# A change to a kernel

A Trainium2 kernel in Tile for eight cores. Each change is traced through the code before it is run; then its result is given, and at the end why.

## The inputs

From the reference program:

~~~python
kernel_name = 'mk_recurrent_d2_jaxref_r8_580015'
~~~

The reference program's inputs, by name, type and shape, before any split over the cores:

~~~text
L0_attn_x: bfloat16 [8, 512, 128]
L0_attn_Wq: bfloat16 [128, 1024]
L0_attn_Wk: bfloat16 [128, 1024]
L0_attn_Wv: bfloat16 [128, 1024]
L0_attn_pre_proj: bfloat16 [16, 16]
L0_attn_post_proj: bfloat16 [16, 16]
L0_attn_mem_k: bfloat16 [16, 16, 64]
L0_attn_mem_v: bfloat16 [16, 16, 64]
L0_attn_Wo: bfloat16 [1024, 128]
L0_attn_bo: bfloat16 [128]
L0_ffn_W1: bfloat16 [8, 128, 256]
L0_ffn_b1: bfloat16 [8, 256]
L0_ffn_W3: bfloat16 [8, 128, 256]
L0_ffn_b3: bfloat16 [8, 256]
L0_ffn_W2: bfloat16 [8, 256, 128]
L0_ffn_b2: bfloat16 [8, 128]
L0_ffn_Wg: bfloat16 [128, 8]
L0_ffn_bg: bfloat16 [8]
L0_ffn_Wf: bfloat16 [128, 128]
L0_ffn_bf: bfloat16 [128]
L1_attn_norm_w: bfloat16 [128]
L1_attn_norm_b: bfloat16 [128]
L1_attn_qkv_w: bfloat16 [384, 128]
L1_attn_qkv_b: bfloat16 [384]
L1_attn_proj_w: bfloat16 [128, 128]
L1_attn_proj_b: bfloat16 [128]
L1_ffn_Wr: bfloat16 [128, 8]
L1_ffn_W1: bfloat16 [8, 128, 512]
L1_ffn_b1: bfloat16 [8, 512]
L1_ffn_W2: bfloat16 [8, 512, 128]
L1_ffn_b2: bfloat16 [8, 128]
~~~

## The kernel

This version passes the check below. Parts that the changes do not touch are left out, as marked.

~~~python
import concourse.bass as bass
from concourse import mybir
F32 = mybir.dt.float32
F16 = mybir.dt.float16
BF = mybir.dt.bfloat16
ALU = mybir.AluOpType
ACT = mybir.ActivationFunctionType
AX = mybir.AxisListType
ALL = ("core_a", "core_b", "hbm")
SC = 1024.0
EPS = 1e-5
def input_shard_spec():
    return {
        "L0_attn_x": (ALL, None, None),
    }
def kernel(tc, ins, outs):
    nc = tc.nc
    ins = {k: v[:] for k, v in ins.items()}
    out = outs[0]
    pid = nc.scalar.partition_id()
    V, S, G, T = nc.vector, nc.scalar, nc.gpsimd, nc.tensor
    with tc.sbuf_pool(name="cst", bufs=1) as cst, tc.sbuf_pool(name="wrk", bufs=2) as wrk, tc.psum_pool(
        name="ps", bufs=1
    ) as ps, tc.manual_schedule():
        def big(dt=F32, n=512):
            return ps.tile([128, n], dt, name="big", tag="big", bufs=4)
        def pt(dt=F32, n=512):
            return ps.tile([128, n], dt, name="pt", tag="pt", bufs=3)
        def acc():
            return ps.tile([128, 512], F32, name="acc", tag="acc", bufs=1)
        def C(shape, dt, name, tag=None):
            return cst.tile(shape, dt, name=name, tag=tag or name)
# ... lines 33 to 45 left out
        rows = C([64, 128], BF, "rows")
        brow = C([1, 128 * 3 + 8 + 384 + 1024], BF, "brow")
        o_bo, o_bf, o_pb, o_bg, o_qkv, o_b2 = 0, 128, 256, 384, 392, 776
        b2l0 = C([8, 128], BF, "b2l0")
        b1l1 = C([8, 512], BF, "b1l1")
# ... lines 51 to 54 left out
        w1b = C([128, 8, 512], BF, "w1b", "sh_w1b")
# ... lines 56 to 75 left out
        for x, nm in enumerate(("L0_attn_mem_k", "L0_attn_mem_v")):
# ... lines 77 to 79 left out
        ld(out=pf[:, 1], in_=ins["L0_attn_post_proj"])
        ld(out=rows[32:33], in_=ins["L1_attn_norm_w"].unsqueeze(0))
        ld(out=rows[33:34], in_=ins["L1_attn_norm_b"].unsqueeze(0))
        ld(out=rows[34:37], in_=ins["L1_attn_qkv_b"].rearrange("(r p) -> r p", p=128))
        ld(out=brow[:, o_bo : o_bo + 128], in_=ins["L0_attn_bo"].unsqueeze(0))
        ld(out=brow[:, o_bf : o_bf + 128], in_=ins["L0_ffn_bf"].unsqueeze(0))
        ld(out=wf[:], in_=ins["L0_ffn_Wf"])
        ld(out=qkvw[:], in_=ins["L1_attn_qkv_w"].rearrange("(r p) c -> p r c", p=128))
        ld(out=projw[:], in_=ins["L1_attn_proj_w"])
        ld(out=brow[:, o_pb : o_pb + 128], in_=ins["L1_attn_proj_b"].unsqueeze(0))
        ld(out=brow[:, o_qkv : o_qkv + 384], in_=ins["L1_attn_qkv_b"].unsqueeze(0))
        ld(out=wr[:], in_=ins["L1_ffn_Wr"])
        ld(out=brow[:, o_b2 : o_b2 + 1024], in_=ins["L1_ffn_b2"].rearrange("e c -> (e c)").unsqueeze(0))
        ld(out=b1l1[:], in_=ins["L1_ffn_b1"])
        for e in range(8):
            ld(out=w2b[:, e], in_=ins["L1_ffn_W2"][e].rearrange("(k p) o -> p k o", p=128))
        ident = C([128, 128], F32, "ident")
        identb = C([128, 128], BF, "identb")
        identh = C([128, 128], F16, "identh")
        identk = C([128, 128], F16, "identk")
        cmask = C([128, 128], F16, "cmask")
        ones = C([128, 128], BF, "ones")
        ones32 = C([1, 128], F32, "ones32")
        ltri = C([128, 128], BF, "ltri")
        iota = C([128, 80], F32, "iota")
        mhalf = C([128, 8], F32, "mhalf")
        sel64 = C([16, 16, 64], BF, "sel64")
        sel16 = C([16, 16, 16], BF, "sel16")
        sel80 = C([8, 8, 80], BF, "sel80")
        mask16 = C([128, 16], F32, "mask16")
        bd = C([128, 2, 8, 2, 16], BF, "bd")
        V.memset(mhalf[:], -0.5)
        G.memset(ident[:], 0.0)
        G.affine_select(
            out=ident[:], in_=ident[:], pattern=[[-1, 128]], compare_op=ALU.not_equal, fill=1.0, base=0, channel_multiplier=1
        )
        V.memset(ones[:], 1.0)
        V.memset(ones32[:], 1.0)
        V.memset(bd[:], 0.0)
        V.tensor_copy(identb[:], ident[:])
        V.tensor_copy(sel64[:], ident[0:16, 0:16].unsqueeze(2).to_broadcast([16, 16, 64]))
        S.preload_act_table(ACT.Exp)
        G.tensor_copy(sel16[:], ident[0:16, 0:16].unsqueeze(2).to_broadcast([16, 16, 16]))
        G.tensor_copy(identh[:], ident[:])
        V.tensor_scalar(identk[:], ident[:], 1024.0, None, op0=ALU.mult)
        G.memset(ltri[:], 1.0)
        G.affine_select(
# ... lines 127 to 129 left out
        def norm_stats(src, dst):
            st = wrk.tile([128, 6], F32, name="bnst", bufs=4)
            V.bn_stats(st[:], src)
            return lambda: V.bn_aggr(dst, st[:])
        mv = C([128, 4, 2], F32, "mv")
        ag = [norm_stats(x_sb[:, b], mv[:, b]) for b in range(4)]
# ... lines 136 to 142 left out
        def warm(k, rhs, ps_):
            for _ in range(k):
                T.matmul(ps_[:], ones[:], rhs, start=True, stop=True)
# ... lines 146 to 153 left out
        wqT = C([128, 8, 128], F32, "wqT")
# ... lines 155 to 181 left out
        wqkT = C([128, 256], F32, "wqkT")
# ... lines 183 to 229 left out
        def fold_scale():
            m = big()
            for c in range(8):
                sl = sel64[:, 2 * c : 2 * c + 2].rearrange("p a b -> p (a b)")
                T.matmul(m[:, c * 2 : c * 2 + 2], sl, pre_o[:], start=True, stop=True)
                T.matmul(m[:, 16 + c * 2 : 18 + c * 2], sl, postT_o[:], start=True, stop=True)
            V.tensor_scalar(preP[:], m[:, 0:16].rearrange("p (c o) -> p c o", o=2), SC * 0.125, None, op0=ALU.mult)
            V.tensor_copy(postP[:], m[:, 16:32].rearrange("p (c o) -> p c o", o=2))
        def fold_wk(c0):
            sl = slice(c0, c0 + 4)
            V.tensor_tensor(
                wks[:, sl],
                tk_[:, c0 * 128 : c0 * 128 + 512].rearrange("p (c a) -> p c a", a=128).unsqueeze(2).to_broadcast([128, 4, 2, 128]),
                preP[:, sl].unsqueeze(3).to_broadcast([128, 4, 2, 128]),
                op=ALU.mult,
            )
# ... lines 246 to 275 left out
        def memory():
# ... lines 277 to 305 left out
            yield
            V.tensor_scalar(pp2[:, 0], m[:, 0:32].rearrange("p (g k) -> p g k", g=2), SC * 0.125, None, op0=ALU.mult)
            V.tensor_copy(pp2[:, 1], m[:, 32:64].rearrange("p (g k) -> p g k", g=2))
            S.copy(tk[:], p[:, 0:256].rearrange("p (g a) -> p g a", g=2))
            S.copy(zv[:], p[:, 256:512].rearrange("p (g a) -> p g a", g=2))
            yield
            for g in range(2):
                for w, kr in enumerate((kronk, kronv)):
                    G.tensor_tensor(
                        kr[:, g],
                        pp2[:, w, g].unsqueeze(2).to_broadcast([128, 16, 16]),
                        mask16[:].unsqueeze(1).to_broadcast([128, 16, 16]),
                        op=ALU.mult,
                    )
                yield
# ... lines 321 to 327 left out
                    T.matmul(p[:, 256 + q * 128 : 384 + q * 128], kronv[:, g, 8 * q : 8 * q + 8].rearrange("p k m -> p (k m)"), zv[:, g], start=(g == 0), stop=(g == 1))
            yield
            S.copy(rh[:].rearrange("p k m -> p (k m)"), p[:, 0:256])
            S.copy(vm[:], p[:, 256:512].rearrange("p (g a) -> p g a", g=2))
            V.tensor_tensor(rl[:].rearrange("p k m -> p (k m)"), p[:, 0:256], rh[:].rearrange("p k m -> p (k m)"), op=ALU.subtract)
        bg = []
        def run_bg(k):
            for gen in list(bg[:k]):
                try:
                    next(gen)
                except StopIteration:
                    bg.remove(gen)
        yh = C([128, 16, 512], F16, "yh")
        yl = C([128, 16, 512], F16, "yl")
        cat = {}
        def y_one(k):
            p = big()
            r, o = k // 2, (k % 2) * 128
            mh, ml = every[:, r, o : o + 128], every[:, r, 256 + o : 384 + o]
            T.matmul(p[:], mh, xh[:], start=True, stop=False)
            T.matmul(p[:], mh, xl[:], start=False, stop=False)
            T.matmul(p[:], ml, xh[:], start=False, stop=True)
            S.copy(yh[:, k], p[:])
            V.tensor_tensor(yl[:, k], p[:], yh[:, k], op=ALU.subtract)
        def mem_d(b):
            p = pt()
            ib = slice(b * 128, b * 128 + 128)
            rhf, rlf = rh[:].rearrange("p k m -> p (k m)"), rl[:].rearrange("p k m -> p (k m)")
            T.matmul(p[:, 0:256], xh[:, ib], rhf, start=True, stop=False)
            T.matmul(p[:, 0:256], xh[:, ib], rlf, start=False, stop=False)
            T.matmul(p[:, 0:256], xl[:, ib], rhf, start=False, stop=True)
            cat[b] = wrk.tile([128, 16, 32], F32, name="cat", bufs=2)
            S.copy(cat[b][:, :, 8:24], p[:, 0:256].rearrange("p (k m) -> p k m", m=16))
        fold_scale()
        t = big(BF, 1024)
        T.transpose(t[:, 0:32], rows[0:32], identb[0:32, 0:32])
        V.tensor_copy(cols[:, 0:32], t[:, 0:32])
        fold_wk(0)
        with tc.collective(replica_groups=[list(range(8))], shared_outs=[every[:]], sems=1) as cc:
# ... lines 367 to 371 left out
            def ffn_silu(i):
                hs[i] = wrk.tile([128, 512], F16, name="hs", tag="aT", bufs=6)
                S.activation(hs[i][:], t1s[i][:], ACT.Silu)
            def ffn_out(e):
                y = pt()
                for b in range(4):
                    bs = slice(b * 128, b * 128 + 128)
                    for k in range(2):
                        T.matmul(y[:, bs], hs[2 * e + k][:, bs], w2[:, 2 * e + k], start=(k == 0), stop=(k == 1))
                yw[e] = wrk.tile([128, 4, 128], F16, name="yw", tag="dg", bufs=3)
                V.tensor_tensor(
                    yw[e][:], y[:].rearrange("p (b o) -> p b o", b=4), w0[:, :, e : e + 1].to_broadcast([128, 4, 128]), op=ALU.mult
                )
            def ffn_mix(e):
                for b in range(4):
                    T.matmul(mx_ps[:, b * 128 : b * 128 + 128], yw[e][:, b], identh[:], start=False, stop=(e == 7), skip_group_check=True)
            bg = [gates(), fold()]
            for i in range(16):
# ... lines 390 to 393 left out
                t1 = t1s[i] = wrk.tile([128, 512], F32, name="t1", bufs=4)
# ... lines 395 to 424 left out
            y_one(3)
            S.copy(mixT[:], mx_ps[:])
        ld(out=w1b[:], in_=ins["L1_ffn_W1"].rearrange("e c h -> c e h"))
        u = C([128, 4, 16, 128], F16, "u")
        def u_quarter(jb, q):
            p = pt()
            T.matmul(p[:], xh[:, jb * 128 : jb * 128 + 128], every[:, 2 * q : 2 * q + 2, 512:768], start=True, stop=True)
            S.copy(u[:, jb, 4 * q : 4 * q + 4].rearrange("p h c -> p (h c)"), p[:])
        x1 = C([128, 4, 128], F32, "x1", "xn32")
        x1p = C([128, 4, 128], F32, "x1p")
        xn1h = C([128, 4, 128], F16, "xn1h")
        xnT16 = C([128, 512], F16, "xnT16")
        hnT16 = C([128, 512], F16, "hnT16")
        qk = C([128, 4, 256], F32, "qk", "sh_qk")
        sel1 = C([128, 4, 8], BF, "sel1")
        D1 = C([128, 4, 8, 80], F16, "D1", "sh_d1")
        CT = C([80, 8, 512], F16, "CT", "sh_ct")
        wr32 = C([128, 8], F32, "wr32")
        qkb32 = C([1, 256], F32, "qkb32")
        g0 = C([128, 4, 128], F32, "g0")
        def setup_bg():
            p = pt()
            for b in range(4):
                o = p[:, b * 128 : b * 128 + 128]
                T.matmul(o, mixT[:, b * 128 : b * 128 + 128], wf[:], start=True, stop=False)
                T.matmul(o, ones[0:1, :], brow[:, o_bf : o_bf + 128], start=False, stop=True)
            yield
            th = C([128, 4, 128], F32, "th0")
            pv = p[:].rearrange("p (b c) -> p b c", b=4)
            S.activation(th[:], pv, ACT.Tanh, scale=0.5)
            yield
            V.scalar_tensor_tensor(g0[:], th[:], 1.0, pv, op0=ALU.add, op1=ALU.mult)
            yield
            t = pt(BF, 1024)
            T.transpose(t[:, 0:32], rows[32:64], identb[32:64, 32:64])
            for r in range(2):
                T.transpose(t[:, 128 + 128 * r : 256 + 128 * r], qkvw[:, r], identb[:])
            T.transpose(t[:, 384:512], projw[:], identb[:])
            yield
            S.copy(wqkT[:], t[:, 128:384])
            S.copy(projT[:], t[:, 384:512])
            V.tensor_copy(cols[:, 32:64], t[:, 0:32])
            yield
            G.tensor_copy(bvc[:], cols[:, 36:37])
            G.tensor_copy(sel80[:, 0:4], ident[0:8, 0:4].unsqueeze(2).to_broadcast([8, 4, 80]))
            yield
            G.tensor_copy(wr32[:], wr[:])
            G.tensor_copy(sel80[:, 4:8], ident[0:8, 4:8].unsqueeze(2).to_broadcast([8, 4, 80]))
            yield
            G.tensor_copy(qkb32[:], brow[:, o_qkv : o_qkv + 256])
            yield
            for q in range(4):
                u_quarter(1, q)
                yield
        def u_bg(jb):
            for q in range(4):
                u_quarter(jb, q)
                yield
        def layer1_block(b, s_ps):
            bs = slice(b * 128, b * 128 + 128)
            tmp = wrk.tile([128, 128], F32, name="l1tmp")
            V.scalar_tensor_tensor(tmp[:], s_ps, 0.5, g0[:, b], op0=ALU.mult, op1=ALU.mult)
            V.tensor_tensor(x1[:, b], tmp[:], x_sb[:, b], op=ALU.add)
            for j in range(4):
                ld(out=x1p[32 * b : 32 * b + 32, j], in_=x1[j:128:4, b])
            yield
            mv1 = wrk.tile([128, 2], F32, name="mv1")
            norm_stats(x1[:, b], mv1[:])()
            yield
            ve = wrk.tile([128, 2], F32, name="ve")
            V.tensor_scalar(ve[:, 0:1], mv1[:, 1:2], EPS, None, op0=ALU.add)
            yield
            rc = wrk.tile([128, 1], F32, name="rc")
            V.reciprocal(rc[:], ve[:, 0:1])
            yield
            V.tensor_scalar(ve[:, 1:2], mv1[:, 1:2], rc[:], EPS, op0=ALU.mult, op1=ALU.add)
            rr = wrk.tile([128, 2], F32, name="rr")
            G.tensor_tensor(rr[:], ve[:], mhalf[:, 0:2], op=ALU.pow)
            yield
            last = b == 3
            xn1 = wrk.tile([128, 128], F32, name="xn1")
            V.tensor_scalar(xn1[:], x1[:, b], mv1[:, 0:1], rr[:, 0:1], op0=ALU.subtract, op1=ALU.mult)
            xn2 = wrk.tile([128, 128], F32, name="xn2")
            S.activation(xn2[:], xn1[:], ACT.Copy, scale=rr[:, 1:2])
            G.tensor_copy(xn1h[:, b], xn1[:])
            yield
            m = pt()
            T.transpose(m[:, 0:128], xn1[:], ident[:])
            m2 = pt()
            T.transpose(m2[:, 0:128], xn2[:], ident[:])
            if last:
                warm(1, xh[:], fin["wt"])
            yield
            xnT = wrk.tile([128, 128], F32, name="xnT")
            if last:
                V.tensor_copy(xnT[:], m[:, 0:128])
            else:
                S.copy(xnT[:], m[:, 0:128])
            hnT = wrk.tile([128, 128], F32, name="hnT")
            S.activation(hnT[:], m2[:, 0:128], ACT.Identity, scale=cols[:, 32:33], bias=cols[:, 33:34])
            G.tensor_copy(xnT16[:, bs], xnT[:])
            G.tensor_copy(hnT16[:, bs], hnT[:])
            yield
            m = pt()
            T.matmul(m[:, 0:8], xnT[:], wr32[:], start=True, stop=True)
            if last:
                warm(2, xh[:], fin["wt"])
            if not last:
                mq = pt()
                T.matmul(mq[:, 0:256], hnT[:], wqkT[:], start=True, stop=False)
                T.matmul(mq[:, 0:256], ones32[:], qkb32[:], start=False, stop=True)
            yield
            lgp = m[:, 0:8]
            gm = wrk.tile([128, 8], F32, name="gm")
            V.max(gm[:], lgp)
            V.tensor_scalar(sel1[:, b], lgp, gm[:, 1:2], None, op0=ALU.is_ge)
            ng = wrk.tile([128, 1], F32, name="ng")
            V.tensor_scalar(ng[:], gm[:, 0:1], -1.0, None, op0=ALU.mult)
            ge = wrk.tile([128, 8], F32, name="ge")
            gs = wrk.tile([128, 1], F32, name="gs")
            S.activation(ge[:], lgp, ACT.Exp, bias=ng[:], accum_out=gs[:])
            if not last:
                S.copy(qk[:, b], mq[:, 0:256])
            yield
            m = pt()
            for bb in range(b):
                T.matmul(m[:, 0:8], ones[:], sel1[:, bb], start=(bb == 0), stop=False)
            T.matmul(m[:, 0:8], ltri[:], sel1[:, b], start=(b == 0), stop=True)
            if last:
                warm(3, xh[:], fin["wt"])
            yield
            po = wrk.tile([128, 8], F32, name="po")
            V.scalar_tensor_tensor(po[:], sel1[:, b], -4096.0, m[:, 0:8], op0=ALU.mult, op1=ALU.add)
            yield
            for e4 in (0, 4):
                V.tensor_tensor(
                    D1[:, b, e4 : e4 + 4],
                    po[:, e4 : e4 + 4].unsqueeze(2).to_broadcast([128, 4, 80]),
                    iota[:].unsqueeze(1).to_broadcast([128, 4, 80]),
                    op=ALU.is_equal,
                )
            if last:
                dispatch(3)
                fin["hnT"] = hnT
            yield
            V.reciprocal(gs[:], gs[:])
            yield
            p1 = wrk.tile([128, 8], F32, name="p1")
            V.tensor_scalar(p1[:], ge[:], gs[:], None, op0=ALU.mult)
            dp = wrk.tile([128, 8, 80], F16, name="dp")
            for q in range(4):
                yield
                G.tensor_tensor(
                    dp[:, 2 * q : 2 * q + 2],
                    D1[:, b, 2 * q : 2 * q + 2],
                    p1[:, 2 * q : 2 * q + 2].unsqueeze(2).to_broadcast([128, 2, 80]),
                    op=ALU.mult,
                )
            if last:
                fin["dp"] = dp
                return
            yield
            ct_block(b, dp)
            yield
        def ct_block(b, dp):
            mt = pt(F16, 1024)
            for e in range(8):
                T.transpose(mt[0:80, e * 128 : e * 128 + 128], dp[:, e], identh[:])
            S.copy(CT[:, :, b * 128 : b * 128 + 128], mt[0:80, :].rearrange("p (e t) -> p e t", e=8))
        fin = {}
        def dispatch(b):
            f = D1[:, b].rearrange("p e s -> p (e s)")
            for half in range(2):
                T.matmul(
                    fin["bp"][half][:, 0:320], xn1h[:, b], f[:, 320 * half : 320 * half + 320], start=(b == 0), stop=(b == 3)
                )
        se = sel80[:].rearrange("p e s -> p (e s)")
        def hidden_bias(k, half):
            hp = big()
            T.matmul(
                hp[:, 0:320],
                b1l1[:, k * 128 : k * 128 + 128],
                se[:, 320 * half : 320 * half + 320],
                start=True,
                stop=True,
                skip_group_check=True,
            )
            return hp
        def pre_tail():
            fin["sm"] = pt()
            for b in range(3):
                T.matmul(fin["sm"][:, 0:128], qk[:, b, 0:128], qk[:, b, 128:256], start=(b == 0), stop=False)
            yield
            fin["bp"] = [big(), big()]
            for b in range(3):
                dispatch(b)
            yield
            fin["hp"] = [hidden_bias(0, 0), hidden_bias(0, 1)]
            fin["wt"] = acc()
            warm(4, xh[:], fin["wt"])
            yield
        PER = (4, 2, 1, 1)
        steps = [(b, h) for b in range(4) for h in range(0, 16, PER[b])]
        NS = len(steps)
# ... lines 629 to 634 left out
        plan = {}
        def at(step, phase, f):
            plan.setdefault((step, phase), []).append(f)
        def flush(step, phase):
            for f in plan.pop((step, phase), []):
                f()
        def emit_d(n):
            b, h0 = steps[n]
            W = 128 * (b + 1)
            ib = slice(b * 128, b * 128 + 128)
            dt_ = dof[n] = big()
            for i in range(PER[b]):
                d = dt_[:, i * W : i * W + W]
                h = h0 + i
                T.matmul(d, yh[:, h, ib], xh[:, 0:W], start=True, stop=False, skip_group_check=True)
                T.matmul(d, yh[:, h, ib], xl[:, 0:W], start=False, stop=False, skip_group_check=True)
                T.matmul(d, yl[:, h, ib], xh[:, 0:W], start=False, stop=False, skip_group_check=True)
# ... lines 652 to 654 left out
        def emit_top(n):
            b, h0 = steps[n]
            W = 128 * (b + 1)
            P = PER[b]
            ct = cat[b]
            for h in range(h0, h0 + P):
                V.max(ct[:, h, 24:32], ct[:, h, 0:24])
            nb_ = wrk.tile([128, P], F32, name=f"nb{P}", bufs=4)
            G.tensor_scalar(nb_[:], ct[:, h0 : h0 + P, 24], -1.0 / SC, None, op0=ALU.mult)
            def exp():
                e16 = etile[n] = wrk.tile([128, 512], F16, name="e16", bufs=3)
                for i in range(P):
                    S.activation(e16[:, i * W : i * W + W], dof[n][:, i * W : i * W + W], ACT.Exp, bias=nb_[:, i : i + 1], scale=1.0 / SC)
            at(n + 1, "exp", exp)
            at(n + 2, "mask", lambda: emit_mask(n))
            if h0 + P in ends[b]:
                emit_group(n, ends[b][h0 + P])
        def emit_mask(n):
            b, h0 = steps[n]
            W = 128 * (b + 1)
            if h0 % 4 == 0:
                atile[b, h0 // 4] = wrk.tile([128, 4, 512], F16, name="A", bufs=3)
            A = atile[b, h0 // 4]
# ... lines 678 to 688 left out
        def emit_group(n0, gn):
# ... lines 690 to 693 left out
            te = wrk.tile([128, 4, 24], F32, name="te", bufs=5)[:, 0:gn]
            den = wrk.tile([128, 4], F32, name="den", bufs=6)[:, 0:gn]
            dg = wrk.tile([128, 4, 128], F16, name="dg", tag="dg", bufs=3)
            mk = wrk.tile([128, 4, 16], F32, name="mk", bufs=5)[:, 0:gn]
            if h % 8 == 0:
                amt[b, h // 8] = wrk.tile([128, 8, 16], F16, name="am", bufs=4)
            am = amt[b, h // 8]
            hh = h % 8
            G.tensor_tensor(te, ct[:, :, 8:32], ct[:, :, 24:25].to_broadcast([128, gn, 24]), op=ALU.subtract)
            at(n0 + 1, "exp", lambda: S.activation(te, te, ACT.Exp, scale=1.0 / SC))
            at(n0 + 2, "v0", lambda: V.tensor_reduce(den, te[:, :, 16:24], axis=AX.X, op=ALU.add))
            at(n0 + 2, "v1", lambda: V.reciprocal(den, den))
            def late():
                V.tensor_tensor(mk, ct[:, :, 8:24], ct[:, :, 31:32].to_broadcast([128, gn, 16]), op=ALU.is_ge)
            at(n0 + 2, "v0", late)
            def dgs(i, k):
                G.tensor_tensor(
                    dg[:, i : i + k],
                    identh[:].unsqueeze(1).to_broadcast([128, k, 128]),
                    den[:, i : i + k].unsqueeze(2).to_broadcast([128, k, 128]),
                    op=ALU.mult,
                )
            def am1():
                G.tensor_tensor(mk, mk, te[:, :, 0:16], op=ALU.mult)
            def am2():
                G.tensor_tensor(am[:, hh : hh + gn], mk, den.unsqueeze(2).to_broadcast([128, gn, 16]), op=ALU.mult)
            late_t = 4
            for i in range(0, gn, per):
                at(n0 + 3 + i // per, "g", lambda i=i: dgs(i, per))
                at(n0 + late_t + i // per, "t", lambda i=i: emit_t(b, h, i, dg, n0 + late_t + i // per))
            at(n0 + 3 + (b >= 2), "g", am1)
            at(n0 + 3 + 2 * (b >= 2), "g", am2)
            if (h + gn) % 8 == 0:
                sm = n0 + 5 + 2 * (b >= 2)
                at(sm, "t", lambda: emit_mem(b, h, am, sm))
        def emit_mem(b, h, am, step):
            p = pt(F16, 1024)
            T.transpose(p[:, 0:128], am[:].rearrange("p h m -> p (h m)"), identh[:])
            amT = wrk.tile([128, 128], F16, name="amT")
            S.copy(amT[:], p[:, 0:128])
            def av(sp, last):
                T.matmul(sp, amT[:], vm[:, h // 8], start=False, stop=last)
            at(step + 1 + (b >= 2), "av", lambda: emit_av(b, av))
        def emit_t(b, h, i0, dg, step):
            W = 128 * (b + 1)
            A = atile[b, h // 4]
            p = pt()
            P = PER[b]
            for i in range(P):
                for jb in range(b + 1):
                    o = i * W + jb * 128
                    T.matmul(p[:, o : o + 128], A[:, h % 4 + i0 + i, jb * 128 : 128 + jb * 128], dg[:, i0 + i], start=True, stop=True)
            aT = wrk.tile([128, 512], F16, name="aT", tag="aT", bufs=6)
            S.copy(aT[:, 0 : W * P], p[:, 0 : W * P])
            def av(sp, last):
                for i in range(P):
                    for jb in range(b + 1):
                        o = i * W + jb * 128
                        T.matmul(
                            sp,
                            aT[:, o : o + 128],
                            u[:, jb, h + i0 + i],
                            start=False,
                            stop=(last and i == P - 1 and jb == b),
                        )
            at(step + 1 + (b >= 2), "av", lambda: emit_av(b, av))
        avcount = {b: 0 for b in range(4)}
        avtotal = {b: 16 // PER[b] + 2 for b in range(4)}
        def emit_av(b, f):
            if b not in s_of:
                s_of[b] = acc()
                T.matmul(s_of[b][:, 0:128], ones[0:1, :], brow[:, o_bo : o_bo + 128], start=True, stop=False)
            f(s_of[b][:, 0:128], avcount[b] == avtotal[b] - 1)
            avcount[b] += 1
            if avcount[b] == avtotal[b]:
                l1 = layer1_block(b, s_of[b][:, 0:128])
                next(l1)
                bg.append(l1)
        n = 0
        while n < NS or plan:
            flush(n, "v0")
            if n < NS:
                b, h = steps[n]
                emit_d(n)
                if b < 3 and h == 16 - max(4, PER[b]):
                    mem_d(b + 1)
            flush(n, "t")
            flush(n, "exp")
            flush(n, "g")
            flush(n, "mask")
            if n < NS:
                emit_top(n)
                if b == 0:
                    for k in range(h + 4, min(h + 8, 16)):
                        y_one(k)
            flush(n, "v1")
            flush(n, "av")
            b = steps[min(n, NS - 1)][0]
            for _ in range((3, 2, 1, 1)[b]):
                run_bg(1 if b < 2 else 2)
            n += 1
        bg.append(pre_tail())
        while bg:
            run_bg(len(bg))
        buf = C([128, 640], F16, "buf")
        V.tensor_copy(buf[:, 0:320], fin["bp"][0][:, 0:320])
        S.copy(buf[:, 320:640], fin["bp"][1][:, 0:320])
        hT = C([128, 4, 640], F16, "hT", "sh_ht")
        def hidden(k):
            for half in range(2):
                hp = fin["hp"][half] if k == 0 else hidden_bias(k, half)
                for e4 in range(4):
                    e = half * 4 + e4
                    T.matmul(
                        hp[:, 80 * e4 : 80 * e4 + 80],
                        w1b[:, e, k * 128 : k * 128 + 128],
                        buf[:, e * 80 : e * 80 + 80],
                        start=False,
                        stop=True,
                        skip_group_check=True,
                    )
                if half:
                    V.tensor_scalar(hT[:, k, 320:640], hp[:, 0:320], 0.0, None, op0=ALU.max)
                else:
                    S.activation(hT[:, k, 0:320], hp[:, 0:320], ACT.Relu)
        m = fin["sm"]
        rsq = float(1.0 / (512.0**0.5))
        nm = C([128, 1], F32, "nm")
        pe = C([128, 128], F32, "pe")
        psum_ = C([128, 1], F32, "psum_")
        ph = C([128, 128], F16, "ph")
        wp = C([128, 128], F16, "wp")
        wpp = C([128, 128], F16, "wpp")
        brw = C([1, 128], F16, "brw")
        s1h = C([128, 512], F32, "s1h", "wqkT_s1h")
        mq = pt()
        T.matmul(mq[:, 0:256], fin["hnT"][:], wqkT[:], start=True, stop=False)
        T.matmul(mq[:, 0:256], ones32[:], qkb32[:], start=False, stop=True)
        hidden(0)
        S.copy(qk[:, 3], mq[:, 0:256])
        hidden(1)
        T.matmul(m[:, 0:128], qk[:, 3, 0:128], qk[:, 3, 128:256], start=False, stop=True)
        V.tensor_reduce(nm[:], m[:, 0:128], axis=AX.X, op=ALU.max)
        hidden(2)
        V.tensor_scalar(nm[:], nm[:], -rsq, None, op0=ALU.mult)
        S.activation(pe[:], m[:, 0:128], ACT.Exp, bias=nm[:], scale=rsq, accum_out=psum_[:])
        V.reciprocal(psum_[:], psum_[:])
        hidden(3)
        V.tensor_scalar(ph[:], pe[:], psum_[:], None, op0=ALU.mult)
        ct_block(3, fin["dp"])
        yps = [big(), big()]
        ye = C([80, 8, 128], F16, "ye", "wqT")
        s1_ps = acc()
        hn4 = hnT16[:].rearrange("c (p j) -> c j p", j=4)
        xn4 = xnT16[:].rearrange("c (p j) -> c j p", j=4)
        CT4 = CT[:].rearrange("s e (p j) -> s e j p", j=4)
        def expert_out(e):
            yp = yps[e // 4]
            for k in range(4):
                T.matmul(
                    yp[0:80, (e % 4) * 128 : (e % 4) * 128 + 128],
                    hT[:, k, e * 80 : e * 80 + 80],
                    w2b[:, e, k],
                    start=False,
                    stop=(k == 3),
                    skip_group_check=True,
                )
        def s1_part(j):
            o = s1_ps[:, j * 128 : j * 128 + 128]
            T.matmul(o, hn4[:, j], wpp[:], start=True, stop=False)
            T.matmul(o, ones[0:1, :], brw[:], start=False, stop=False)
            T.matmul(o, xn4[:, j], identh[:], start=False, stop=True)
        for half in range(2):
            T.matmul(
                yps[half][0:80, :], ones[0:1, 0:80], brow[:, o_b2 + 512 * half : o_b2 + 512 * half + 512], start=True, stop=True, skip_group_check=True
            )
        for e in range(2):
            expert_out(e)
        m = pt()
        T.matmul(m[:, 0:128], ph[:], projT[:], start=True, stop=True)
        S.copy(wp[:], m[:, 0:128])
        for e in range(2, 4):
            expert_out(e)
        V.tensor_copy(ye[:, 0:4].rearrange("p e c -> p (e c)"), yps[0][0:80, :])
        m = pt()
        T.matmul(m[:, 0:128], qkvw[:, 2], wp[:], start=True, stop=True)
        T.matmul(m[0:1, 128:256], bvc[:], wp[:], start=True, stop=True)
        S.copy(wpp[:], m[:, 0:128])
        V.tensor_tensor(brw[:], m[0:1, 128:256], brow[:, o_pb : o_pb + 128], op=ALU.add)
        for e in range(4, 7):
            expert_out(e)
        for j in range(4):
            s1_part(j)
        S.activation(s1h[:], s1_ps[:], ACT.Copy, scale=0.5)
        expert_out(7)
        S.copy(ye[:, 4:6].rearrange("p e c -> p (e c)"), yps[1][0:80, 0:256])
        V.tensor_copy(ye[:, 6:8].rearrange("p e c -> p (e c)"), yps[1][0:80, 256:512])
        x2 = C([128, 2, 256], BF, "x2")
        allx = C([128, 2, 8, 256], BF, "allx", "sh_ev")
        with tc.collective(replica_groups=[list(range(8))], shared_outs=[allx[:]], sems=2) as cc:
            ops = [pt(), pt()]
            for j in range(4):
                for e in range(8):
                    T.matmul(
                        ops[j // 2][:, (j % 2) * 128 : (j % 2) * 128 + 128], CT4[:, e, j], ye[:, e], start=(e == 0), stop=(e == 7)
                    )
            for q in range(2):
                op = ops[q][:, 0:256]
                th = wrk.tile([128, 256], F32, name="th", tag="e16", bufs=3)
                S.activation(th[:], op, ACT.Tanh, scale=0.5)
                wv_ = wrk.tile([128, 256], F32, name="wv_", tag="dg", bufs=3)
                V.tensor_tensor(wv_[:], op, s1h[:, q * 256 : q * 256 + 256], op=ALU.mult)
                V.scalar_tensor_tensor(wv_[:], th[:], 1.0, wv_[:], op0=ALU.add, op1=ALU.mult)
                V.tensor_tensor(x2[:, q], wv_[:], x1p[:, 2 * q : 2 * q + 2].rearrange("p j c -> p (j c)"), op=ALU.add)
                cc.remote_dma_broadcast_einops(allx[:, q], x2[:, q], remote_sem=cc.sems[q], repeat="R p f -> S p R f")
            for q in range(2):
                cc.wait_inc(cc.sems[q], 16, acquire=[allx[:, q]])
        for q in range(2):
            for r in (0, 4):
                eng = nc.sync if r else nc.scalar
                eng.dma_start(
                    out=out[r : r + 4].rearrange("r (p j) c -> p r j c", j=4)[:, :, 2 * q : 2 * q + 2],
# ... lines 916 to 918 left out
~~~

## The check

Each version is built for the chip and then run in the instruction-level simulator with its race detector on. The run must end, and the outputs must be finite and agree with the reference within bounds. A version can fail by a data race, a semaphore race, a deadlock, NaN or inf, wrong values, a read of memory that it has not written, or a refusal by the build. The simulator fills memory that was never written with NaN and refuses most reads of bytes that still belong to an earlier tile. Tile gives a tile its slot at its first write; tiles of one tag take their slots in the order in which the code first writes them, while other ready work may be reordered; a deadlock over slots is found when the kernel is built.

## Change 1, to the kernel above

~~~diff
--- before.py
+++ after.py
@@ -105,7 +105,6 @@
         mhalf = C([128, 8], F32, "mhalf")
         sel64 = C([16, 16, 64], BF, "sel64")
         sel16 = C([16, 16, 16], BF, "sel16")
-        sel80 = C([8, 8, 80], BF, "sel80")
         mask16 = C([128, 16], F32, "mask16")
         bd = C([128, 2, 8, 2, 16], BF, "bd")
         V.memset(mhalf[:], -0.5)
@@ -331,10 +330,13 @@
             S.copy(vm[:], p[:, 256:512].rearrange("p (g a) -> p g a", g=2))
             V.tensor_tensor(rl[:].rearrange("p k m -> p (k m)"), p[:, 0:256], rh[:].rearrange("p k m -> p (k m)"), op=ALU.subtract)
         bg = []
-        def run_bg(k):
+        light = {}
+        def run_bg(k, only_light=False):
             for gen in list(bg[:k]):
+                if only_light and not light.get(id(gen)):
+                    continue
                 try:
-                    next(gen)
+                    light[id(gen)] = next(gen)
                 except StopIteration:
                     bg.remove(gen)
         yh = C([128, 16, 512], F16, "yh")
@@ -442,6 +444,7 @@
         wr32 = C([128, 8], F32, "wr32")
         qkb32 = C([1, 256], F32, "qkb32")
         g0 = C([128, 4, 128], F32, "g0")
+        b1T = C([128, 4, 8], F32, "b1T")
         def setup_bg():
             p = pt()
             for b in range(4):
@@ -460,16 +463,17 @@
             for r in range(2):
                 T.transpose(t[:, 128 + 128 * r : 256 + 128 * r], qkvw[:, r], identb[:])
             T.transpose(t[:, 384:512], projw[:], identb[:])
+            for k in range(4):
+                T.transpose(t[:, 512 + 8 * k : 520 + 8 * k], b1l1[:, k * 128 : k * 128 + 128], identb[0:8, 0:8])
             yield
             S.copy(wqkT[:], t[:, 128:384])
             S.copy(projT[:], t[:, 384:512])
             V.tensor_copy(cols[:, 32:64], t[:, 0:32])
+            V.tensor_copy(b1T[:].rearrange("p k e -> p (k e)"), t[:, 512:544])
             yield
             G.tensor_copy(bvc[:], cols[:, 36:37])
-            G.tensor_copy(sel80[:, 0:4], ident[0:8, 0:4].unsqueeze(2).to_broadcast([8, 4, 80]))
             yield
             G.tensor_copy(wr32[:], wr[:])
-            G.tensor_copy(sel80[:, 4:8], ident[0:8, 4:8].unsqueeze(2).to_broadcast([8, 4, 80]))
             yield
             G.tensor_copy(qkb32[:], brow[:, o_qkv : o_qkv + 256])
             yield
@@ -487,16 +491,16 @@
             V.tensor_tensor(x1[:, b], tmp[:], x_sb[:, b], op=ALU.add)
             for j in range(4):
                 ld(out=x1p[32 * b : 32 * b + 32, j], in_=x1[j:128:4, b])
-            yield
+            yield True
             mv1 = wrk.tile([128, 2], F32, name="mv1")
             norm_stats(x1[:, b], mv1[:])()
-            yield
+            yield True
             ve = wrk.tile([128, 2], F32, name="ve")
             V.tensor_scalar(ve[:, 0:1], mv1[:, 1:2], EPS, None, op0=ALU.add)
-            yield
+            yield True
             rc = wrk.tile([128, 1], F32, name="rc")
             V.reciprocal(rc[:], ve[:, 0:1])
-            yield
+            yield True
             V.tensor_scalar(ve[:, 1:2], mv1[:, 1:2], rc[:], EPS, op0=ALU.mult, op1=ALU.add)
             rr = wrk.tile([128, 2], F32, name="rr")
             G.tensor_tensor(rr[:], ve[:], mhalf[:, 0:2], op=ALU.pow)
@@ -552,10 +556,10 @@
             T.matmul(m[:, 0:8], ltri[:], sel1[:, b], start=(b == 0), stop=True)
             if last:
                 warm(3, xh[:], fin["wt"])
-            yield
+            yield True
             po = wrk.tile([128, 8], F32, name="po")
             V.scalar_tensor_tensor(po[:], sel1[:, b], -4096.0, m[:, 0:8], op0=ALU.mult, op1=ALU.add)
-            yield
+            yield True
             for e4 in (0, 4):
                 V.tensor_tensor(
                     D1[:, b, e4 : e4 + 4],
@@ -566,14 +570,14 @@
             if last:
                 dispatch(3)
                 fin["hnT"] = hnT
-            yield
+            yield True
             V.reciprocal(gs[:], gs[:])
-            yield
+            yield True
             p1 = wrk.tile([128, 8], F32, name="p1")
             V.tensor_scalar(p1[:], ge[:], gs[:], None, op0=ALU.mult)
             dp = wrk.tile([128, 8, 80], F16, name="dp")
             for q in range(4):
-                yield
+                yield True
                 G.tensor_tensor(
                     dp[:, 2 * q : 2 * q + 2],
                     D1[:, b, 2 * q : 2 * q + 2],
@@ -585,7 +589,7 @@
                 return
             yield
             ct_block(b, dp)
-            yield
+            yield True
         def ct_block(b, dp):
             mt = pt(F16, 1024)
             for e in range(8):
@@ -598,18 +602,6 @@
                 T.matmul(
                     fin["bp"][half][:, 0:320], xn1h[:, b], f[:, 320 * half : 320 * half + 320], start=(b == 0), stop=(b == 3)
                 )
-        se = sel80[:].rearrange("p e s -> p (e s)")
-        def hidden_bias(k, half):
-            hp = big()
-            T.matmul(
-                hp[:, 0:320],
-                b1l1[:, k * 128 : k * 128 + 128],
-                se[:, 320 * half : 320 * half + 320],
-                start=True,
-                stop=True,
-                skip_group_check=True,
-            )
-            return hp
         def pre_tail():
             fin["sm"] = pt()
             for b in range(3):
@@ -619,7 +611,6 @@
             for b in range(3):
                 dispatch(b)
             yield
-            fin["hp"] = [hidden_bias(0, 0), hidden_bias(0, 1)]
             fin["wt"] = acc()
             warm(4, xh[:], fin["wt"])
             yield
@@ -718,13 +709,19 @@
             def am2():
                 G.tensor_tensor(am[:, hh : hh + gn], mk, den.unsqueeze(2).to_broadcast([128, gn, 16]), op=ALU.mult)
             late_t = 4
+            end = b == 3 and h + gn == 16
             for i in range(0, gn, per):
+                if end:
+                    at(n0 + 3, "g", lambda i=i: dgs(i, per))
+                    at(n0 + 4, "t", lambda i=i: emit_t(b, h, i, dg, n0 + 4))
+                    continue
                 at(n0 + 3 + i // per, "g", lambda i=i: dgs(i, per))
                 at(n0 + late_t + i // per, "t", lambda i=i: emit_t(b, h, i, dg, n0 + late_t + i // per))
-            at(n0 + 3 + (b >= 2), "g", am1)
-            at(n0 + 3 + 2 * (b >= 2), "g", am2)
+            late_m = b >= 2 and not end
+            at(n0 + 3 + late_m, "g", am1)
+            at(n0 + 3 + 2 * late_m, "g", am2)
             if (h + gn) % 8 == 0:
-                sm = n0 + 5 + 2 * (b >= 2)
+                sm = n0 + (4 if end else 5 + 2 * (b >= 2))
                 at(sm, "t", lambda: emit_mem(b, h, am, sm))
         def emit_mem(b, h, am, step):
             p = pt(F16, 1024)
@@ -733,7 +730,7 @@
             S.copy(amT[:], p[:, 0:128])
             def av(sp, last):
                 T.matmul(sp, amT[:], vm[:, h // 8], start=False, stop=last)
-            at(step + 1 + (b >= 2), "av", lambda: emit_av(b, av))
+            at(step + 1 + (b >= 2 and step < NS), "av", lambda: emit_av(b, av))
         def emit_t(b, h, i0, dg, step):
             W = 128 * (b + 1)
             A = atile[b, h // 4]
@@ -756,7 +753,7 @@
                             start=False,
                             stop=(last and i == P - 1 and jb == b),
                         )
-            at(step + 1 + (b >= 2), "av", lambda: emit_av(b, av))
+            at(step + 1 + (b >= 2 and step < NS), "av", lambda: emit_av(b, av))
         avcount = {b: 0 for b in range(4)}
         avtotal = {b: 16 // PER[b] + 2 for b in range(4)}
         def emit_av(b, f):
@@ -780,6 +777,8 @@
             flush(n, "t")
             flush(n, "exp")
             flush(n, "g")
+            if n > NS - 10:
+                run_bg(2, True)
             flush(n, "mask")
             if n < NS:
                 emit_top(n)
@@ -799,23 +798,11 @@
         V.tensor_copy(buf[:, 0:320], fin["bp"][0][:, 0:320])
         S.copy(buf[:, 320:640], fin["bp"][1][:, 0:320])
         hT = C([128, 4, 640], F16, "hT", "sh_ht")
-        def hidden(k):
-            for half in range(2):
-                hp = fin["hp"][half] if k == 0 else hidden_bias(k, half)
-                for e4 in range(4):
-                    e = half * 4 + e4
-                    T.matmul(
-                        hp[:, 80 * e4 : 80 * e4 + 80],
-                        w1b[:, e, k * 128 : k * 128 + 128],
-                        buf[:, e * 80 : e * 80 + 80],
-                        start=False,
-                        stop=True,
-                        skip_group_check=True,
-                    )
-                if half:
-                    V.tensor_scalar(hT[:, k, 320:640], hp[:, 0:320], 0.0, None, op0=ALU.max)
-                else:
-                    S.activation(hT[:, k, 0:320], hp[:, 0:320], ACT.Relu)
+        yps = [big(), big()]
+        ye = C([80, 8, 128], F16, "ye", "wqT")
+        hn4 = hnT16[:].rearrange("c (p j) -> c j p", j=4)
+        xn4 = xnT16[:].rearrange("c (p j) -> c j p", j=4)
+        CT4 = CT[:].rearrange("s e (p j) -> s e j p", j=4)
         m = fin["sm"]
         rsq = float(1.0 / (512.0**0.5))
         nm = C([128, 1], F32, "nm")
@@ -826,27 +813,22 @@
         wpp = C([128, 128], F16, "wpp")
         brw = C([1, 128], F16, "brw")
         s1h = C([128, 512], F32, "s1h", "wqkT_s1h")
-        mq = pt()
-        T.matmul(mq[:, 0:256], fin["hnT"][:], wqkT[:], start=True, stop=False)
-        T.matmul(mq[:, 0:256], ones32[:], qkb32[:], start=False, stop=True)
-        hidden(0)
-        S.copy(qk[:, 3], mq[:, 0:256])
-        hidden(1)
-        T.matmul(m[:, 0:128], qk[:, 3, 0:128], qk[:, 3, 128:256], start=False, stop=True)
-        V.tensor_reduce(nm[:], m[:, 0:128], axis=AX.X, op=ALU.max)
-        hidden(2)
-        V.tensor_scalar(nm[:], nm[:], -rsq, None, op0=ALU.mult)
-        S.activation(pe[:], m[:, 0:128], ACT.Exp, bias=nm[:], scale=rsq, accum_out=psum_[:])
-        V.reciprocal(psum_[:], psum_[:])
-        hidden(3)
-        V.tensor_scalar(ph[:], pe[:], psum_[:], None, op0=ALU.mult)
-        ct_block(3, fin["dp"])
-        yps = [big(), big()]
-        ye = C([80, 8, 128], F16, "ye", "wqT")
-        s1_ps = acc()
-        hn4 = hnT16[:].rearrange("c (p j) -> c j p", j=4)
-        xn4 = xnT16[:].rearrange("c (p j) -> c j p", j=4)
-        CT4 = CT[:].rearrange("s e (p j) -> s e j p", j=4)
+        def hidden(half, k):
+            hp = big()
+            for e4 in range(4):
+                e = half * 4 + e4
+                T.matmul(hp[:, 80 * e4 : 80 * e4 + 80], w1b[:, e, k * 128 : k * 128 + 128], buf[:, e * 80 : e * 80 + 80], start=True, stop=True)
+            for e4 in range(4):
+                e = half * 4 + e4
+                o, i = hT[:, k, 80 * e : 80 * e + 80], hp[:, 80 * e4 : 80 * e4 + 80]
+                if e4 % 2:
+                    V.tensor_scalar(o, i, b1T[:, k, e : e + 1], 0.0, op0=ALU.add, op1=ALU.max)
+                else:
+                    S.activation(o, i, ACT.Relu, bias=b1T[:, k, e : e + 1])
+        def out_bias(half):
+            T.matmul(
+                yps[half][0:80, :], ones[0:1, 0:80], brow[:, o_b2 + 512 * half : o_b2 + 512 * half + 512], start=True, stop=True, skip_group_check=True
+            )
         def expert_out(e):
             yp = yps[e // 4]
             for k in range(4):
@@ -858,33 +840,51 @@
                     stop=(k == 3),
                     skip_group_check=True,
                 )
-        def s1_part(j):
-            o = s1_ps[:, j * 128 : j * 128 + 128]
-            T.matmul(o, hn4[:, j], wpp[:], start=True, stop=False)
-            T.matmul(o, ones[0:1, :], brw[:], start=False, stop=False)
-            T.matmul(o, xn4[:, j], identh[:], start=False, stop=True)
-        for half in range(2):
-            T.matmul(
-                yps[half][0:80, :], ones[0:1, 0:80], brow[:, o_b2 + 512 * half : o_b2 + 512 * half + 512], start=True, stop=True, skip_group_check=True
-            )
-        for e in range(2):
-            expert_out(e)
+        out_bias(0)
+        out_bias(1)
+        mq = pt()
+        hidden(0, 0)
+        hidden(0, 1)
+        T.matmul(mq[:, 0:256], fin["hnT"][:], wqkT[:], start=True, stop=False)
+        T.matmul(mq[:, 0:256], ones32[:], qkb32[:], start=False, stop=True)
+        hidden(0, 2)
+        S.copy(qk[:, 3], mq[:, 0:256])
+        hidden(0, 3)
+        s1_ps = acc()
+        for j in range(4):
+            T.matmul(s1_ps[:, j * 128 : j * 128 + 128], xn4[:, j], identh[:], start=True, stop=True, skip_group_check=True)
+        T.matmul(m[:, 0:128], qk[:, 3, 0:128], qk[:, 3, 128:256], start=False, stop=True)
+        V.tensor_reduce(nm[:], m[:, 0:128], axis=AX.X, op=ALU.max)
+        hidden(1, 0)
+        V.tensor_scalar(nm[:], nm[:], -rsq, None, op0=ALU.mult)
+        S.activation(pe[:], m[:, 0:128], ACT.Exp, bias=nm[:], scale=rsq, accum_out=psum_[:])
+        expert_out(0)
+        hidden(1, 1)
+        V.reciprocal(psum_[:], psum_[:])
+        V.tensor_scalar(ph[:], pe[:], psum_[:], None, op0=ALU.mult)
+        expert_out(1)
+        hidden(1, 2)
         m = pt()
         T.matmul(m[:, 0:128], ph[:], projT[:], start=True, stop=True)
         S.copy(wp[:], m[:, 0:128])
-        for e in range(2, 4):
-            expert_out(e)
-        V.tensor_copy(ye[:, 0:4].rearrange("p e c -> p (e c)"), yps[0][0:80, :])
+        expert_out(2)
+        hidden(1, 3)
         m = pt()
         T.matmul(m[:, 0:128], qkvw[:, 2], wp[:], start=True, stop=True)
         T.matmul(m[0:1, 128:256], bvc[:], wp[:], start=True, stop=True)
         S.copy(wpp[:], m[:, 0:128])
         V.tensor_tensor(brw[:], m[0:1, 128:256], brow[:, o_pb : o_pb + 128], op=ALU.add)
-        for e in range(4, 7):
-            expert_out(e)
+        expert_out(3)
+        ct_block(3, fin["dp"])
+        V.tensor_copy(ye[:, 0:4].rearrange("p e c -> p (e c)"), yps[0][0:80, :])
+        expert_out(4)
+        expert_out(5)
         for j in range(4):
-            s1_part(j)
+            o = s1_ps[:, j * 128 : j * 128 + 128]
+            T.matmul(o, hn4[:, j], wpp[:], start=False, stop=False, skip_group_check=True)
+            T.matmul(o, ones[0:1, :], brw[:], start=False, stop=True, skip_group_check=True)
         S.activation(s1h[:], s1_ps[:], ACT.Copy, scale=0.5)
+        expert_out(6)
         expert_out(7)
         S.copy(ye[:, 4:6].rearrange("p e c -> p (e c)"), yps[1][0:80, 0:256])
         V.tensor_copy(ye[:, 6:8].rearrange("p e c -> p (e c)"), yps[1][0:80, 256:512])
~~~

### Trace

1. Diff, in order.
 - `sel80` is dropped (1280 B per partition).
 - `run_bg` gains `only_light` and a `light` dict holding the last yielded value.
 - `b1T` [128,4,8] F32 (128 B) is added.
 - `setup_bg` gains four transposes of `b1l1` into `t[:, 512:544]` and a copy to `b1T`; the `sel80` copies go.
 - Several yields of `layer1_block` become `yield True`.
 - `hidden_bias` and `fin["hp"]` (two `big` slots) go.
 - The last group of b=3 (`end`) runs its `dgs`, `emit_t`, `am1`, `am2`, `emit_mem` earlier; `av` delays shrink once `step >= NS`.
 - `run_bg(2, True)` runs for n > NS-10.
 - The tail is reordered: `yps` is taken early, `hidden(half, k)` has per-expert bias, and `s1_ps` (tag `acc`) is started with four xn matmuls and finished later with `start=False`.

2. `b1T`. `b1l1` is bf16 [8,512], loaded by `ld(out=b1l1[:], ...)`. Each transpose of [8,128] with `identb[0:8, 0:8]` gives [128,8] bf16 at byte 1024 + 16k of a 2 KiB bank, aligned and of even length. The copy on V leaves b1T[p,k,e] = b1[e, k*128+p]. In `hidden` the output partition is the column of `w1b[:, e, k*128 : k*128+128]`, so `b1T[:, k, e : e + 1]` is the right per-partition bias, F32, legal for V's `tensor_scalar` and S's `activation`. `setup_bg` finishes long before the tail. Closed.

3. Do any uses of the removed names remain? `sel80` and `se` served only `hidden_bias`, and `fin["hp"]` only the old `hidden`. All users are gone.

4. Schedule of the `end` group. NS = 4+8+16+16 = 44, so the last step is n0 = 43. `te` is exponentiated at 44 and `den`, `mk` are ready at 45. `dgs`, `am1`, `am2` run at 46 "g", and `emit_t` and `emit_mem` at 47 "t". The last mask is at 43+2 = 45, before 47. `av` lands at 47+1+0 = 48. The preceding group's `am2` is at its n0+5. The contents of `ends` are left out; a preceding group with n0 of at most 41 gives 46, before the transposition of `am` at 47. That rests on an unseen line and is not used against the change.

5. `avtotal[3]` = 18: sixteen from `emit_t`, two from `emit_mem`. With shortened delays, step 43 goes to 45, 44 to 45, 45 to 46, 46 to 47, and 47 to 48. All finish by 48, so `stop` falls on the eighteenth. The `aT` tag has 6 slots; at 47 at most two earlier tiles and up to four new ones are live. Closed.

6. Could the shorter tail overfill `pt` (3 slots) and deadlock? `fin["sm"]` holds one, and block 3's `m`, `m2` hold two between its segments 7 and 8. A `ct_block(2)` between them would need a fourth slot. Block 2 starts at n = 27+7+2 = 36 and reaches segment 2 there. With light turns: 37 gives 3, 4; 38 gives 5, 6; 39 to 43 give 7 to 11; 44 gives 12, 13; 45 gives 14, 15; 46 gives 16, 17; 47 gives 18, 19; 48 gives 20, which is `ct_block(2)`. That comes before `pre_tail` writes `sm`. This assumes block 2 is among the first two generators; block 1, started at 17, ends at 36. Light segments are those after a `yield True`, and none of them allocates a `pt` tile.

7. `fin` order. Block 3 has done segments 1 and 2 at n = 48. Rounds then pair segment 3 with `sm`, 4 with `bp`, 5 with `wt`, so `warm` in segment 7 finds `fin["wt"]`, and `dispatch(3)` in segment 13 finds `bp` and follows the dispatch of blocks 0 to 2. `qk[:, 2]` and `D1[:, 2]` were written at 42 and 44. A stale `id(gen)` entry could only add a light turn, and the first yield is light anyway.

8. `big` (4 slots): `bp` takes two, `yps` two, and `hidden` reuses the two that `bp` leaves after the `buf` copies. Must slots go round in turn, which would make the third `hidden` tile wait on `yps[0]`? The language takes slots from a free pool, so the third can take the slot of a finished `hidden` tile. Each `hp` is read at once by S and V in one bank; Tile orders same-bank accesses by two engines.

9. `hidden` banks. The four matmuls have `start=True, stop=True` on disjoint 80-column ranges, and nothing accumulates later. As the Trainium skill's PSUM page states, `first_mm` clears the written bits and not the data, so earlier columns keep their values. Closed. `yps[half]` starts with one matmul over all 512 columns, setting every bit for partitions 0..79; the expert matmuls with `start=False` then add. Closed too.

10. `s1_ps`. New code first runs, for j = 0..3, `T.matmul(s1_ps[:, j * 128 : j * 128 + 128], xn4[:, j], identh[:], start=True, stop=True, skip_group_check=True)`. One tile [128,512] F32 is exactly one 2 KiB bank. Do the four partial sums stay open for adding? The Trainium skill's PSUM page says a `first_mm` matmul clears the bits of the whole bank on the quadrants it writes, and that a later matmul without it overwrites where the bit is clear. All four cover 128 partitions. By hand:
 - j=0 sets bits 0..127.
 - j=1 clears all, sets 128..255.
 - j=2 clears all, sets 256..383.
 - j=3 clears all, sets 384..511.
 The data of all four remain, but only the bits of columns 384..511 are set.

11. Later: `T.matmul(o, hn4[:, j], wpp[:], start=False, stop=False, ...)`. At j=0 the bits of 0..127 are clear, so the xn data are overwritten by the attention term and the bits become set; the `brw` matmul then adds. The same happens at j=1 and j=2. Only j=3 keeps its xn term. The old `s1_part` finished all three matmuls of one j before the next start, so no open sum was cleared. `skip_group_check=True` leaves the bits as they are.

12. Consequence: `s1h` = 0.5 × s1 lacks xn for three of four token phases j. It multiplies the gated expert output in `V.tensor_tensor(wv_[:], op, s1h[...])` and goes into `x2` and the output. Values stay finite, since all bytes are written. xn is the normalised activation, of order one, so the loss may be large against a tolerance set for fp16 and bf16 rounding.

13. Remaining tail. `s1_ps` takes the single `acc` slot after the last `warm` on `fin["wt"]`. `xnT16` and `hnT16` are complete from segment 8. `pe` reads the old `m` before it is rebound. `ct_block(3)` precedes the final matmuls on `CT4`. `ye` shares tag `wqT`, whose use is early. No fault there.

14. Weighing: the scheduling changes and the bias move trace clean, apart from left-out lines. The clearing of the bits in `s1_ps` by the later `start=True` matmuls holds on every schedule, because TensorE's matmuls run in order, and raises no error. The forecast is a run that ends with finite, wrong outputs.

Verdict before the run: it gives wrong values (chance of passing: 4 in 100).

### Result

The version failed with a data race.

~~~text
concourse.bass_interp.WorkerRaceCondition: Worker process crashed during simulation: 1 (exit code 1), 2 (exit code 1), 3 (exit code 1), 4 (exit code 1), 5 (exit code 1), 6 (exit code 1), 7 (exit code 1), 8 (exit code 1)
Worker 1 raised bass_rust.PsumBankConflict: PSUM bank conflict (core 0): PE WRITE(pt_973) and the earlier PE WRITE(pt_973) both use PSUM bank 3, partitions 0-31, and nothing orders them: the earlier instruction is PE instruction #702 and engine PE is only synchronized with PE instructions through #688. PSUM collision: two Tensor Engine matmuls from different row tiles (stationary operands at SBUF partitions 32 and 0, tiling mode 32x128) write the same PSUM bank quadrant (partitions 0-127 and 0-127) without ordering. The PE array runs different row tiles of one tiling mode concurrently; on trn2 [cut]
Prior Instruction I-974 :  PE Matmult out=[dt.bfloat16@pt_973_set:[[1024, 128], [1, 32]]] in=[dt.bfloat16@identb_172_set+4128:[[128, 32], [1, 32]], dt.bfloat16@rows_118_set+4096:[[128, 32], [1, 128]]] start_tensor_calc=True stop_tensor_calc=True is_transpose=True tile_size=(32, 128) tile_position=(32, 0) ldweights=False  layer=timed_kernel
Current Instruction I-978 :  PE Matmult out=[dt.bfloat16@pt_973_set+512:[[1024, 128], [1, 8]]] in=[dt.bfloat16@identb_172_set:[[128, 8], [1, 8]], dt.bfloat16@b1l1_121_set:[[512, 8], [1, 128]]] start_tensor_calc=True stop_tensor_calc=True is_transpose=True tile_size=(32, 128) tile_position=(0, 0) ldweights=False  layer=timed_kernel
Prior Instruction Traceback:
File "kernel.py", line 792, in kernel
run_bg(1 if b < 2 else 2)
File "kernel.py", line 339, in run_bg
light[id(gen)] = next(gen)
File "kernel.py", line 462, in setup_bg
T.transpose(t[:, 0:32], rows[32:64], identb[32:64, 32:64])
Current Instruct
~~~

## Trying a fix

PE Matmults I-974 and I-978 write pt_973, PSUM bank 3, unordered. I-974 is setup_bg's transpose of rows[32:64], on a stationary operand at partition 32, tile position (32, 0). I-978 is the added transpose of b1l1 with identb[0:8, 0:8], at position (0, 0), in the same 32x128 mode. Both cover partitions 0-127 of one bank; their byte ranges are disjoint, but the bank and quadrants collide. The full-height transposes between them leave the pair unordered. The message is cut after "on trn2". A repair must give the b1l1 transposes their own PSUM tile; taking it after the copies out of t holds no extra tile across a yield. Steps 10 to 12 name a second fault: four start=True matmuls in s1_ps leave only the last quarter's bits set. Only j=0 should start.

~~~diff
--- before.py
+++ after.py
@@ -464,11 +464,12 @@
                 T.transpose(t[:, 128 + 128 * r : 256 + 128 * r], qkvw[:, r], identb[:])
             T.transpose(t[:, 384:512], projw[:], identb[:])
-            for k in range(4):
-                T.transpose(t[:, 512 + 8 * k : 520 + 8 * k], b1l1[:, k * 128 : k * 128 + 128], identb[0:8, 0:8])
             yield
             S.copy(wqkT[:], t[:, 128:384])
             S.copy(projT[:], t[:, 384:512])
             V.tensor_copy(cols[:, 32:64], t[:, 0:32])
-            V.tensor_copy(b1T[:].rearrange("p k e -> p (k e)"), t[:, 512:544])
+            tb = pt(BF, 1024)
+            for k in range(4):
+                T.transpose(tb[:, 8 * k : 8 * k + 8], b1l1[:, k * 128 : k * 128 + 128], identb[0:8, 0:8])
+            V.tensor_copy(b1T[:].rearrange("p k e -> p (k e)"), tb[:, 0:32])
             yield
             G.tensor_copy(bvc[:], cols[:, 36:37])
@@ -853,5 +854,5 @@
         s1_ps = acc()
         for j in range(4):
-            T.matmul(s1_ps[:, j * 128 : j * 128 + 128], xn4[:, j], identh[:], start=True, stop=True, skip_group_check=True)
+            T.matmul(s1_ps[:, j * 128 : j * 128 + 128], xn4[:, j], identh[:], start=(j == 0), stop=True, skip_group_check=True)
         T.matmul(m[:, 0:128], qk[:, 3, 0:128], qk[:, 3, 128:256], start=False, stop=True)
         V.tensor_reduce(nm[:], m[:, 0:128], axis=AX.X, op=ALU.max)
~~~

Two live tiles never share a bank, and a reused slot waits for its earlier accesses, so the two row tiles are kept apart. The new pt tile is written and read within one segment. In s1_ps the start at j=0 clears the whole bank; the other three xn matmuls overwrite and set their bits, so later terms add everywhere. The remaining risk is the schedule of the end group, which rests on the left-out ends table, and pt pressure. Chance of passing: 80 in 100.

The patched version passed the check.

The run confirms that the patched version passes; it was not run on a chip. The separate `tb` tile cures the row-tile fault. The `b1l1` transposes move one segment of `setup_bg` later and the whole change is kept; the copy to `b1T` stays in its segment. The `start=(j == 0)` hunk follows the PSUM page's rule.

## Why change 1 failed

The deciding rule is in the message and on the Trainium skill's PSUM page: different row tiles of one tiling mode may run concurrently and must not write one bank quadrant unordered. Disjoint columns do not help. Before the change, the other writes to that tile, from `qkvw` and `projw`, used 128 rows, so no second row tile of the mode existed in it.

The PSUM page measured error 1004 or wrong sums for such writes. Three full-array transposes stand between this pair. The detector does not count them as an order, and Tile adds nothing beyond queue order between two TensorE accesses to one bank of one tile. Whether this pair would collide on a chip was not run.

The trace in hindsight. Step 2 went wrong. It closed the new transposes with "at byte 1024 + 16k of a 2 KiB bank, aligned and of even length", checking alignment and length but never comparing the row tiles of the writes that share `t`. The operands `rows[32:64]` and `identb[0:8, 0:8]`, a few lines apart, show them. Step 14 repeated the miss when it let "the bias move trace clean", and its forecast of a run that ends was false: the run stopped at these transposes.

Steps 10 to 12 and 14 forecast lost xn terms as certain. No run showed that failure: the first stopped on the race, and the patched version had already changed the start flags. Step 12 never measured the loss against the bounds. By the PSUM page's rule the starts at j=1 to j=3 clear the bits set before them, so three terms would be lost; no run shows it.

To carry over. When adding a transpose or matmul of fewer than 128 rows to an existing PSUM tile, compare its operands' start partitions with those of the other short-row writes to that tile; different row tiles of one mode must not write one bank quadrant unordered, even at disjoint columns. Separate PSUM tiles are the simple cure in Tile; a synchronised order between the writes would also meet the rule, so the fix's "must" is stricter than the rule.
